# Start-up of the dense phase: first activation load split by tile, early weight fetches, an early square-root table load, and later waits for the constants

A Trainium2 kernel in raw Bass, reviewed for correctness before it was run.

## The reference

~~~python
import numpy as np
import jax
import jax.numpy as jnp
def _softmax(x, axis=-1):
    return jax.nn.softmax(x, axis=axis)
def _gelu(x):
    return jax.nn.gelu(x, approximate=True)
def _silu(x):
    return jax.nn.silu(x)
def _sigmoid(x):
    return jax.nn.sigmoid(x)
def _layernorm(x, axis=-1, eps=1e-05):
    m = jnp.mean(x, axis=axis, keepdims=True)
    v = jnp.var(x, axis=axis, keepdims=True)
    return (x - m) / jnp.sqrt(v + eps)
def _scatter_add(tgt, idx, src, axis=0):
    return tgt.at[idx].add(src)
def _segment_sum(src, seg, n):
    return jax.ops.segment_sum(src, seg, n)
kernel_name = 'mk_prb_d1_jaxref_r8_2254c7'
def setup_inputs(seed: int=0):
    np.random.seed(seed)
    _w = jnp.asarray
    def _L0_attn_setup():
        import jax, jax.numpy as jnp
        import numpy as np
        B, S, H = (1, 256, 512)
        NH = 32
        QK_NOPE, QK_ROPE, V_DIM = (128, 64, 128)
        Q_LORA, KV_LORA = (192, 64)
        EPS = 1e-06
        def _rms_norm(x, w):
            return x * jax.lax.rsqrt(jnp.mean(x * x, axis=-1, keepdims=True) + EPS) * w
        def _rope_cos_sin(seqlen, dim):
            freqs = 1.0 / 10000.0 ** (jnp.arange(0, dim, 2, dtype=jnp.float32) / dim)
            t = jnp.arange(seqlen, dtype=jnp.float32)
            ang = jnp.outer(t, freqs)
            return (jnp.cos(ang), jnp.sin(ang))
        def _apply_rope(x, cos, sin):
            x1 = x[..., 0::2]
            x2 = x[..., 1::2]
            r1 = x1 * cos - x2 * sin
            r2 = x1 * sin + x2 * cos
            return jnp.stack([r1, r2], axis=-1).reshape(x.shape)
        key = jax.random.key(seed)
        ks = jax.random.split(key, 7)
        s = 0.02
        return {'x': jax.random.normal(ks[0], (B, S, H), jnp.float32), 'wq_a': jax.random.normal(ks[1], (Q_LORA, H), jnp.float32) * s, 'q_norm_w': jnp.ones((Q_LORA,), jnp.float32), 'wq_b': jax.random.normal(ks[2], (NH * (QK_NOPE + QK_ROPE), Q_LORA), jnp.float32) * s, 'wkv_a': jax.random.normal(ks[3], (KV_LORA + QK_ROPE, H), jnp.float32) * s, 'kv_norm_w': jnp.ones((KV_LORA,), jnp.float32), 'wkv_b': jax.random.normal(ks[4], (NH * (QK_NOPE + V_DIM), KV_LORA), jnp.float32) * s, 'wo': jax.random.normal(ks[5], (H, NH * V_DIM), jnp.float32) * s}
    _L0_attn_in = _L0_attn_setup()
    def _L0_ffn_setup():
        import jax, jax.numpy as jnp
        import numpy as np
        M = 512
        K = 512
        def _make_2to4_mask(key, shape):
            scores = jax.random.normal(key, shape)
            g = scores.reshape(shape[0], shape[1] // 4, 4)
            rank = jnp.argsort(jnp.argsort(-jnp.abs(g), axis=-1), axis=-1)
            return (rank < 2).reshape(shape).astype(jnp.float32)
        key = jax.random.key(seed)
        k_x, k_w12, k_b12, k_w3, k_b3, k_m = jax.random.split(key, 6)
        x = jax.random.normal(k_x, (4, 256, K), dtype=jnp.float32)
        w12_dense = jax.random.normal(k_w12, (2 * M, K), dtype=jnp.float32) * (1.0 / np.sqrt(K))
        mask12 = _make_2to4_mask(k_m, (2 * M, K))
        w12 = w12_dense * mask12
        b12 = jax.random.normal(k_b12, (2 * M,), dtype=jnp.float32) * 0.01
        w3 = jax.random.normal(k_w3, (M, M), dtype=jnp.float32) * (1.0 / np.sqrt(M))
        b3 = jax.random.normal(k_b3, (M,), dtype=jnp.float32) * 0.01
        return {'x': x, 'w12': w12, 'b12': b12, 'w3': w3, 'b3': b3}
    _L0_ffn_in = _L0_ffn_setup()
    _d = {'L0_attn_x': _L0_attn_in['x'], 'L0_attn_wq_a': _L0_attn_in['wq_a'], 'L0_attn_q_norm_w': _L0_attn_in['q_norm_w'], 'L0_attn_wq_b': _L0_attn_in['wq_b'], 'L0_attn_wkv_a': _L0_attn_in['wkv_a'], 'L0_attn_kv_norm_w': _L0_attn_in['kv_norm_w'], 'L0_attn_wkv_b': _L0_attn_in['wkv_b'], 'L0_attn_wo': _L0_attn_in['wo'], 'L0_ffn_w12': _L0_ffn_in['w12'], 'L0_ffn_b12': _L0_ffn_in['b12'], 'L0_ffn_w3': _L0_ffn_in['w3'], 'L0_ffn_b3': _L0_ffn_in['b3']}
    _x0 = _d['L0_attn_x']
    _d['L0_attn_x'] = jax.random.normal(jax.random.fold_in(jax.random.key(seed), 1), (2, 1024, 512), dtype=_x0.dtype)
    del _x0
    return _d
def reference(L0_attn_x, L0_attn_wq_a, L0_attn_q_norm_w, L0_attn_wq_b, L0_attn_wkv_a, L0_attn_kv_norm_w, L0_attn_wkv_b, L0_attn_wo, L0_ffn_w12, L0_ffn_b12, L0_ffn_w3, L0_ffn_b3):
    def _L0_attn_ref(x, wq_a, q_norm_w, wq_b, wkv_a, kv_norm_w, wkv_b, wo):
        import jax, jax.numpy as jnp
        import numpy as np
        B, S, H = (1, 256, 512)
        NH = 32
        QK_NOPE, QK_ROPE, V_DIM = (128, 64, 128)
        Q_LORA, KV_LORA = (192, 64)
        EPS = 1e-06
        def _rms_norm(x, w):
            return x * jax.lax.rsqrt(jnp.mean(x * x, axis=-1, keepdims=True) + EPS) * w
        def _rope_cos_sin(seqlen, dim):
            freqs = 1.0 / 10000.0 ** (jnp.arange(0, dim, 2, dtype=jnp.float32) / dim)
            t = jnp.arange(seqlen, dtype=jnp.float32)
            ang = jnp.outer(t, freqs)
            return (jnp.cos(ang), jnp.sin(ang))
        def _apply_rope(x, cos, sin):
            x1 = x[..., 0::2]
            x2 = x[..., 1::2]
            r1 = x1 * cos - x2 * sin
            r2 = x1 * sin + x2 * cos
            return jnp.stack([r1, r2], axis=-1).reshape(x.shape)
        b, s, _ = x.shape
        cos, sin = _rope_cos_sin(s, QK_ROPE)
        q = _rms_norm(x @ wq_a.T, q_norm_w) @ wq_b.T
        q = q.reshape(b, s, NH, QK_NOPE + QK_ROPE)
        q_nope, q_pe = (q[..., :QK_NOPE], q[..., QK_NOPE:])
        q_pe = _apply_rope(q_pe, cos[None, :, None, :], sin[None, :, None, :])
        kv = x @ wkv_a.T
        kv_c, k_pe = (kv[..., :KV_LORA], kv[..., KV_LORA:])
        k_pe = _apply_rope(k_pe, cos[None, :, :], sin[None, :, :])
        kv_up = _rms_norm(kv_c, kv_norm_w) @ wkv_b.T
        kv_up = kv_up.reshape(b, s, NH, QK_NOPE + V_DIM)
        k_nope, v = (kv_up[..., :QK_NOPE], kv_up[..., QK_NOPE:])
        scale = 1.0 / jnp.sqrt(jnp.float32(QK_NOPE + QK_ROPE))
        scores = (jnp.einsum('bshd,bthd->bhst', q_nope, k_nope) + jnp.einsum('bshd,btd->bhst', q_pe, k_pe)) * scale
        causal = jnp.tril(jnp.ones((s, s), bool))
        scores = jnp.where(causal[None, None], scores, jnp.finfo(scores.dtype).min)
        probs = jax.nn.softmax(scores, axis=-1)
        out = jnp.einsum('bhst,bthd->bshd', probs, v).reshape(b, s, NH * V_DIM)
        return out @ wo.T
    def _L0_ffn_ref(x, w12, b12, w3, b3):
        import jax, jax.numpy as jnp
        import numpy as np
        M = 512
        K = 512
        def _make_2to4_mask(key, shape):
            scores = jax.random.normal(key, shape)
            g = scores.reshape(shape[0], shape[1] // 4, 4)
            rank = jnp.argsort(jnp.argsort(-jnp.abs(g), axis=-1), axis=-1)
            return (rank < 2).reshape(shape).astype(jnp.float32)
        x12 = jnp.einsum('bsk,mk->bsm', x, w12) + b12
        x1, x2 = jnp.split(x12, 2, axis=-1)
        x4 = jax.nn.silu(x1) * x2
        return jnp.einsum('bsm,nm->bsn', x4, w3) + b3
    x = L0_attn_x
    xn = _layernorm(x, axis=-1)
    x = x + _L0_attn_ref(xn, L0_attn_wq_a, L0_attn_q_norm_w, L0_attn_wq_b, L0_attn_wkv_a, L0_attn_kv_norm_w, L0_attn_wkv_b, L0_attn_wo) + _L0_ffn_ref(xn, L0_ffn_w12, L0_ffn_b12, L0_ffn_w3, L0_ffn_b3)
    return x
_drawn_inputs = setup_inputs
def setup_inputs(seed=0):
    import zlib
    import numpy as np
    out = dict(_drawn_inputs(seed))
    spreads = {'L0_attn_q_norm_w': (1.0, 0.6), 'L0_attn_kv_norm_w': (1.0, 0.6)}
    factors = {'L0_attn_wq_a': 8.0,
     'L0_attn_wq_b': 8.0,
     'L0_attn_wkv_a': 3.233,
     'L0_attn_wkv_b': 3.196,
     'L0_attn_wo': 3.264,
     'L0_ffn_b12': 8.0,
     'L0_ffn_b3': 6.118}
    for name, (base, spread) in spreads.items():
        noise = np.random.default_rng([zlib.crc32(name.encode()), seed]).standard_normal(out[name].shape)
        drawn = base * np.exp(spread * noise) if base else spread * noise
        out[name] = jnp.asarray(drawn.astype(out[name].dtype))
    for name, factor in factors.items():
        out[name] = (out[name] * factor).astype(out[name].dtype)
    return out
~~~

## The kernel before

This version passed the check below.

Parts that the change does not touch are left out, as marked.

~~~python
import numpy as np
from contextlib import ExitStack
import concourse.bass as bass
from concourse import mybir
from concourse.alu_op_type import AluOpType as ALU
ACT = mybir.ActivationFunctionType
AX = mybir.AxisListType
F32 = mybir.dt.float32
F32R = mybir.dt.float32r
F16 = mybir.dt.float16
BF16 = mybir.dt.bfloat16
P = 128
B, S, H = 2, 1024, 512
NH, NOPE, ROPE, VD = 32, 128, 64, 128
QL, KVL = 192, 64
FF = 512
TOK = B * S
NT = TOK // P
ST = S // P
KH = H // P
LAT = QL + KVL + ROPE
PAIRS = NH // 2
SCALE = 1.0 / float(np.sqrt(np.float32(NOPE + ROPE)))
LN_EPS, RMS_EPS = 1e-5, 1e-6
LAT_SPAN, ROPE_SPAN, LEN_EPS = 8.0, 256.0, 1e-30
O_SPAN, W_SPAN = 4096.0, 32768.0
ds = bass.ds
def dense(nc, io, scr, res):
    lat_hi, lat_lo, key_hi, key_lo, ch, cl, q_scale = (
        res[n] for n in ("lat_hi", "lat_lo", "key_hi", "key_lo", "ch", "cl", "q_scale"))
    TC = 4
    NCH = NT // TC
    MT = FF // P
    with ExitStack() as ctx:
        sb = lambda n, s, d: ctx.enter_context(nc.sbuf_tensor(n + "_sb", s, d))
        sem = lambda n: ctx.enter_context(nc.semaphore(n))
        banks = [ctx.enter_context(nc.psum_tensor(f"bank{i}", [P, 512], F32)) for i in range(8)]
        w12h, w12l = sb("w12h", [P, KH, 2 * FF], F32R), sb("w12l", [P, KH, 2 * FF], F32R)
        w3h, w3l = sb("w3h", [P, MT, H], F32R), sb("w3l", [P, MT, H], F32R)
        wlh, wll = sb("wlh", [P, KH, LAT], F32R), sb("wll", [P, KH, LAT], F32R)
        ident = sb("ident", [P, P], F32)
        b12 = sb("b12", [P, 2 * MT], F32)
        b3 = sb("b3", [P, H], F32)
        cos, sin = sb("cos_tok", [P, ST, ROPE // 2], F32), sb("sin_tok", [P, ST, ROPE // 2], F32)
        wcol = sb("wcol", [P, 4], F32)
        scl = sb("scl", [P, 4], F32)
        rope_sq, rope_len, rope_inv = sb("rope_sq", [P, 1], F32), sb("rope_len", [P, 1], F32), sb("rope_inv", [P, 1], F32)
        eps = sb("eps", [P, 3], F32)
        x, xn = sb("x", [P, TC, H], F32), sb("xn", [P, TC, H], F32)
        y = sb("y", [P, TC, H], F32)
        stage = y[:].rearrange("p t c -> p (t c)").rearrange("p (j c) -> p j c", j=2)
        st6, mv = sb("st6", [P, TC, 6], F32), sb("mv", [P, TC, 2], F32)
        fence = sb("fence", [P, 1], F32)
        sd, rsd = sb("sd", [P, TC], F32), sb("rsd", [P, TC], F32)
        xh, xl = sb("xh", [P, KH, TC * P], F32R), sb("xl", [P, KH, TC * P], F32R)
        lat = sb("lat", [P, TC, LAT], F32)
        junk = sb("junk", [P, TC, QL + KVL], BF16)
        ss, rms, rrms = sb("ss", [P, 2, TC], F32), sb("rms", [P, 2, TC], F32), sb("rrms", [P, 2, TC], F32)
        qn = sb("qn", [P, TC, 2 * P], F32)
        kn = sb("kn", [P, TC, KVL + ROPE + KVL], F32)
        rt = sb("rt", [P, 4, TC, ROPE // 2], F32)
        qkf = lat[:].rearrange("p t c -> p (t c)")[:, 0:8 * P].rearrange("p (j k c) -> p j k c", j=2, k=4)
        gate = sb("gate", [P, 2, 512], F32)
        hf = sb("hf", [P, 2, 512], F32)
        hh, hl = sb("hh", [P, MT, 512], F32R), sb("hl", [P, MT, 512], F32R)
        w_in, w_hi, w_lo = [sem("w_in0"), sem("w_in1")], sem("w_hi"), sem("w_lo")
        c_in, c_set, c_ready = sem("c_in"), sem("c_set"), sem("c_ready")
        x_in, y_init = sem("x_in"), sem("y_init")
        stats, mv_ready, sd_ready, rsd_ready, xn_ready = sem("stats"), sem("mv_ready"), sem("sd_ready"), sem("rsd_ready"), sem("xn_ready")
        xt_mm, xh_ready, xl_ready = sem("xt_mm"), sem("xh_ready"), sem("xl_ready")
        lat_mm, ss_ready, lat_ready, rms_ready, rrms_ready = sem("lat_mm"), sem("ss_ready"), sem("lat_ready"), sem("rms_ready"), sem("rrms_ready")
        qn_ready, cn_ready, c16_hi, rot_mul, rot_ready = sem("qn_ready"), sem("cn_ready"), sem("c16_hi"), sem("rot_mul"), sem("rot_ready")
        kt_mm, qkf_ready, qkh_ready, qkl_ready = sem("kt_mm"), sem("qkf_ready"), sem("qkh_ready"), sem("qkl_ready")
        up_mm, gate_ready, hf_ready, hh_ready, hl_ready = (
            sem(n) for n in ("up_mm", "gate_ready", "hf_ready", "hh_ready", "hl_ready"))
        down_mm, y_ready, y_out = sem("down_mm"), sem("y_ready"), sem("y_out")
        rope_in, sq_ready, len_ready, inv_ready, scl_ready = (
            sem(n) for n in ("rope_in", "sq_ready", "len_ready", "inv_ready", "scl_ready"))
        pieces = [("w12", k, 1, w12h, w12l) for k in range(KH)]
        pieces = [("w_lat", 0, 2, wlh, wll), ("w_lat", 2, 2, wlh, wll)] + pieces
        pieces += [("w3", 0, 2, w3h, w3l), ("w3", 2, 2, w3h, w3l)]
        NP = len(pieces)
        NORM_AT = 1
        TURN_AT = {1: (0, 1), 2: (2, 3)}
        SPLIT_AT = {1: (0, 1)}
        SPLIT_LAST = (2, 3)
        NP_LAT, NP_UP = 2, 2 + KH
        def staged(i):
            name, k, n, hi, lo = pieces[i]
            w = io[name].shape[2]
            return stage[:, i % 2, 0:n * w].rearrange("p (k c) -> p k c", k=n), hi[:, k:k + n, :], lo[:, k:k + n, :]
        block = ctx.enter_context(nc.Block())
        @block.sync
        def _(sp):
            sp.dma_start(x[:], io["x"][:, 0:TC, :]).then_inc(x_in, 16)
            sp.dma_start(ident[:], io["ident"]).then_inc(y_out, 16)
            sp.wait_ge(c_set, 1)
            for dst, src in ((b12[:], io["b12"]), (b3[:], io["b3"].broadcast_to([P, H])),
                             (cos[:], io["cos_tok"]), (sin[:], io["sin_tok"]), (wcol[0:KVL, 0:1], io["kvw"]),
                             (wcol[ROPE:P, 1:2], io["kvw"]), (wcol[:, 2:3], io["qnw0"]), (wcol[:, 3:4], io["qnw1"])):
                sp.dma_start(dst, src).then_inc(c_in, 16)
            for i in range(NP):
                if i >= 2:
                    sp.wait_ge(w_lo, i - 1)
                name, k, n, _, _ = pieces[i]
                sp.dma_start(staged(i)[0], io[name][:, k:k + n, :]).then_inc(w_in[i % 2], 16)
            sp.dma_start(gate[:], io["w_rope"]).then_inc(rope_in, 16)
            for n in range(NCH - 1):
                sp.wait_ge(xn_ready, TC * (n + 1))
                sp.wait_ge(y_init, n + 1)
                sp.dma_start(x[:], io["x"][:, ds(TC * n + TC, TC), :]).then_inc(x_in, 16)
                for t in range(TC):
                    sp.wait_ge(y_ready, TC * n + t + 1)
                    sp.dma_start(scr["y"][:, ds(TC * n + t, 1), :], y[:, t:t + 1, :]).then_inc(y_out, 16)
            for t in range(TC):
                sp.wait_ge(y_ready, TC * (NCH - 1) + t + 1)
                sp.dma_start(scr["y"][:, TC * (NCH - 1) + t, :], y[:, t, :]).then_inc(y_out, 16)
            sp.wait_ge(y_out, 16 * (NT + 1))
        @block.gpsimd
        def _(pool):
            pool.wait_ge(c_in, 16 * 8)
            half = ROPE // 2
            for n in range(NCH):
                pool.wait_ge(lat_ready, TC * (n + 1))
                c = cos[:, ds(TC * (n % 2), TC), :]
                s = sin[:, ds(TC * (n % 2), TC), :]
                ev, od = lat[:, :, LAT - ROPE:LAT - half], lat[:, :, LAT - half:LAT]
                nc.gpsimd.tensor_tensor(rt[:, 0], ev, c, ALU.mult)
                nc.gpsimd.tensor_tensor(rt[:, 1], od, s, ALU.mult)
                nc.gpsimd.tensor_tensor(rt[:, 2], ev, s, ALU.mult)
                nc.gpsimd.tensor_tensor(rt[:, 3], od, c, ALU.mult).then_inc(rot_mul, 1)
                pool.wait_ge(rot_mul, n + 1)
                nc.gpsimd.tensor_tensor(kn[:, :, KVL:KVL + half], rt[:, 0], rt[:, 1], ALU.subtract)
                nc.gpsimd.tensor_tensor(kn[:, :, KVL + half:KVL + ROPE], rt[:, 2], rt[:, 3],
                                        ALU.add).then_inc(rot_ready, 1)
                pool.wait_ge(w_lo, NP)
                pool.wait_ge(y_out, 16 * (TC * n + 1))
                for t in range(TC):
                    op = nc.gpsimd.tensor_tensor(y[:, t, :], x[:, t, :], b3[:], ALU.add)
                op.then_inc(y_init, 1)
        @block.scalar
        def _(act):
            def split_weights(i):
                act.wait_ge(w_in[i % 2], 16 * (i // 2 + 1))
                src, hi, _ = staged(i)
                nc.scalar.activation(hi, src, ACT.Copy).then_inc(w_hi, 1)
            def norm_root(n):
                act.wait_ge(mv_ready, TC * (n + 1))
                nc.scalar.activation(sd[:], mv[:, :, 1], ACT.Sqrt, bias=eps[:, 0:1]).then_inc(sd_ready, 1)
            def input_hi(n):
                for t in range(TC):
# ... lines 152 to 154 left out
            def latents(n):
# ... lines 156 to 162 left out
                act.wait_ge(ss_ready, TC * (n + 1))
                nc.scalar.activation(rms[:, 0, :], ss[:, 0, :], ACT.Sqrt, bias=eps[:, 1:2], scale=1.0 / QL)
                nc.scalar.activation(rms[:, 1, :], ss[:, 1, :], ACT.Sqrt, bias=eps[:, 1:2],
                                     scale=1.0 / KVL).then_inc(rms_ready, 1)
            def up_gate(n, m):
                act.wait_ge(up_mm, MT * n + m + 1)
                nc.scalar.activation(gate[:, m % 2, :], banks[4 + 2 * (m % 2)][:], ACT.Silu,
                                     bias=b12[:, m:m + 1]).then_inc(gate_ready, 1)
            def hidden_hi(n, m):
                act.wait_ge(hf_ready, MT * n + m + 1)
                nc.scalar.activation(hh[:, m, :], hf[:, m % 2, :], ACT.Copy).then_inc(hh_ready, 1)
            def latents_hi(n, tiles):
                for t in tiles:
                    act.wait_ge(kt_mm, TC * n + t + 1)
                    if t >= 2:
                        act.wait_ge(qkl_ready, TC * n + t - 1)
                    bank = banks[2 + t % 2]
                    for kind in range(4):
                        op = nc.scalar.activation(qkf[:, t % 2, kind, :], bank[:, kind * P:(kind + 1) * P],
                                                  ACT.Copy, scale=scl[:, kind:kind + 1])
                    op.then_inc(qkf_ready, 1)
                    act.wait_ge(qkf_ready, TC * n + t + 1)
                    at = ds(TC * P * n + t * P, P)
                    nc.scalar.activation(key_hi[:, :, at], qkf[:, t % 2, 0:2], ACT.Copy)
                    nc.scalar.activation(lat_hi[:, :, at], qkf[:, t % 2, 2:4], ACT.Copy).then_inc(qkh_ready, 1)
            def chunk(n, more):
                for m in range(MT):
                    up_gate(n, m)
                    if m >= 1:
                        hidden_hi(n, m - 1)
                    latents_hi(n, SPLIT_AT.get(m, ()))
                    if m == NORM_AT and more:
                        norm_root(n + 1)
                hidden_hi(n, MT - 1)
                if more:
                    input_hi(n + 1)
                latents_hi(n, SPLIT_LAST)
                if more:
                    act.wait_ge(qkl_ready, TC * (n + 1))
                    latents(n + 1)
            act.wait_ge(c_ready, 2)
            norm_root(0)
            for i in range(NP_LAT):
                split_weights(i)
            input_hi(0)
            for i in range(NP_LAT, NP_UP):
                split_weights(i)
            latents(0)
            for i in range(NP_UP, NP):
                split_weights(i)
            act.wait_ge(rope_in, 16)
            nc.scalar.activation(hf[:], gate[:], ACT.Square, accum_out=rope_sq[:]).then_inc(sq_ready, 1)
            act.wait_ge(sq_ready, 1)
            nc.scalar.activation(rope_len[:], rope_sq[:], ACT.Sqrt, bias=eps[:, 2:3], scale=float(H)).then_inc(len_ready, 1)
            act.wait_ge(scl_ready, 1)
            for n in range(NCH - 1):
                chunk(n, True)
            chunk(NCH - 1, False)
        @block.vector
        def _(dve):
            nc.vector.memset(wcol[:], 1.0).then_inc(c_set, 1)
            nc.vector.memset(eps[:, 0:1], LN_EPS)
            nc.vector.memset(eps[:, 1:2], RMS_EPS)
            nc.vector.memset(eps[:, 2:3], LEN_EPS)
            nc.vector.memset(scl[:, 0:2], LAT_SPAN)
            nc.vector.memset(ch[:, :, KVL:], 1.0)
            dve.wait_ge(c_in, 16 * 8)
            nc.vector.tensor_scalar(q_scale[:, 0:2], wcol[:, 0:2], -SCALE / LAT_SPAN, None, ALU.mult).then_inc(c_ready, 1)
            nc.vector.tensor_copy(scl[:, 2:4], wcol[:, 2:4]).then_inc(c_ready, 1)
            def split_weights(i):
                dve.wait_ge(w_hi, i + 1)
                src, hi, lo = staged(i)
                nc.vector.tensor_tensor(lo, src, hi.bitcast(F32), ALU.subtract).then_inc(w_lo, 1)
            def rope_scales():
                dve.wait_ge(len_ready, 1)
                nc.vector.reciprocal(rope_inv[:], rope_len[:]).then_inc(inv_ready, 1)
                nc.vector.tensor_scalar(q_scale[:, 2:3], rope_len[:], -SCALE / ROPE_SPAN, None, ALU.mult)
                for h, rows in ((0, slice(KVL, P)), (1, slice(0, ROPE))):
                    nc.vector.tensor_scalar(q_scale[rows, h:h + 1], rope_len[rows], -SCALE / ROPE_SPAN, None, ALU.mult)
                dve.wait_ge(inv_ready, 1)
                for h, rows in ((0, slice(KVL, P)), (1, slice(0, ROPE))):
                    op = nc.vector.tensor_scalar(scl[rows, h:h + 1], rope_inv[rows], ROPE_SPAN, None, ALU.mult)
                op.then_inc(scl_ready, 1)
            def layer_norm(n):
                dve.wait_ge(x_in, 16 * (n + 1))
                for t in range(TC):
                    nc.vector.bn_stats(st6[:, t, :], x[:, t, :]).then_inc(stats, 1)
                dve.wait_ge(stats, TC * (n + 1))
                nc.vector.memset(fence[:], 0.0)
                for t in range(TC):
                    nc.vector.bn_aggr(mv[:, t, :], st6[:, t, :]).then_inc(mv_ready, 1)
                dve.wait_ge(sd_ready, n + 1)
                nc.vector.reciprocal(rsd[:], sd[:]).then_inc(rsd_ready, 1)
                dve.wait_ge(rsd_ready, n + 1)
                for t in range(TC):
                    nc.vector.tensor_scalar(xn[:, t, :], x[:, t, :], mv[:, t, 0:1], rsd[:, t:t + 1],
                                            ALU.subtract, ALU.mult).then_inc(xn_ready, 1)
            def input_lo(n):
                for t in range(TC):
                    dve.wait_ge(xh_ready, TC * n + t + 1)
                    cols = slice(t * P, (t + 1) * P)
                    nc.vector.tensor_tensor(xl[:, :, cols], banks[t % 2][:].rearrange("p (k c) -> p k c", k=KH),
                                            xh[:, :, cols].bitcast(F32), ALU.subtract).then_inc(xl_ready, 1)
            def latents(n):
                dve.wait_ge(rms_ready, n + 1)
                nc.vector.reciprocal(rrms[:], rms[:]).then_inc(rrms_ready, 1)
                dve.wait_ge(rrms_ready, n + 1)
                for t in range(TC):
                    nc.vector.tensor_scalar(qn[:, t, 0:QL], lat[:, t, 0:QL], rrms[:, 0, t:t + 1], None, ALU.mult)
                    nc.vector.tensor_scalar(qn[:, t, QL:2 * P], lat[:, t, P:QL], rrms[:, 0, t:t + 1], None,
                                            ALU.mult).then_inc(qn_ready, 1)
                    for to in (0, KVL + ROPE):
                        op = nc.vector.tensor_scalar(kn[:, t, to:to + KVL], lat[:, t, QL:QL + KVL],
                                                     rrms[:, 1, t:t + 1], None, ALU.mult)
                    op.then_inc(cn_ready, 1)
                dve.wait_ge(cn_ready, TC * (n + 1))
                nc.vector.tensor_copy(ch[:, ds(TC * n, TC), 0:KVL], kn[:, :, 0:KVL]).then_inc(c16_hi, 1)
                dve.wait_ge(c16_hi, n + 1)
                nc.vector.tensor_tensor(cl[:, ds(TC * n, TC), :], kn[:, :, 0:KVL], ch[:, ds(TC * n, TC), 0:KVL],
                                        ALU.subtract)
            def hidden(n, m):
# ... lines 284 to 286 left out
                nc.vector.scalar_tensor_tensor(out=hf[:, m % 2, :], in0=banks[5 + 2 * (m % 2)][:],
                                               scalar=b12[:, MT + m:MT + m + 1], in1=gate[:, m % 2, :],
                                               op0=ALU.add, op1=ALU.mult).then_inc(hf_ready, 1)
            def hidden_lo(n, m):
                dve.wait_ge(hh_ready, MT * n + m + 1)
                nc.vector.tensor_tensor(hl[:, m, :], hf[:, m % 2, :], hh[:, m, :].bitcast(F32),
                                        ALU.subtract).then_inc(hl_ready, 1)
            def latents_lo(n, tiles):
                for t in tiles:
                    dve.wait_ge(qkh_ready, TC * n + t + 1)
                    at = ds(TC * P * n + t * P, P)
                    nc.vector.tensor_tensor(key_lo[:, :, at], qkf[:, t % 2, 0:2], key_hi[:, :, at], ALU.subtract)
                    nc.vector.tensor_tensor(lat_lo[:, :, at], qkf[:, t % 2, 2:3], lat_hi[:, 0:1, at].bitcast(F32),
                                            ALU.subtract)
                    nc.vector.tensor_tensor(lat_hi[64:P, 1, at], qkf[64:P, t % 2, 3], lat_hi[64:P, 1, at].bitcast(F32),
                                            ALU.subtract).then_inc(qkl_ready, 1)
            def chunk(n, more):
                latents(n)
                for m in range(MT):
                    hidden(n, m)
                    if m >= 1:
                        hidden_lo(n, m - 1)
                    latents_lo(n, SPLIT_AT.get(m, ()))
                    if m == NORM_AT and more:
                        layer_norm(n + 1)
                hidden_lo(n, MT - 1)
                if more:
                    input_lo(n + 1)
                latents_lo(n, SPLIT_LAST)
                dve.wait_ge(y_init, n + 1)
                for t in range(TC):
                    dve.wait_ge(down_mm, TC * n + t + 1)
                    nc.vector.tensor_tensor(y[:, t, :], banks[4 + t][:], y[:, t, :], ALU.add).then_inc(y_ready, 1)
            layer_norm(0)
            for i in range(NP_LAT):
                split_weights(i)
            input_lo(0)
            for i in range(NP_LAT, NP):
                split_weights(i)
            rope_scales()
            for n in range(NCH - 1):
                chunk(n, True)
            chunk(NCH - 1, False)
        @block.tensor
        def _(pe):
            def three(out, terms):
                n = len(terms)
                for i, (lh, ll, rh, rl) in enumerate(terms):
                    nc.tensor.matmul(out, lh, rh, start=(i == 0), stop=False)
                    nc.tensor.matmul(out, lh, rl, start=False, stop=False)
                    mm = nc.tensor.matmul(out, ll, rh, start=False, stop=(i == n - 1))
                return mm
            def turn_input(n):
                for t in range(TC):
                    pe.wait_ge(xn_ready, TC * n + t + 1)
                    if t >= 2:
                        pe.wait_ge(xl_ready, TC * n + t - 1)
                    for k in range(KH):
                        mm = nc.tensor.transpose(banks[t % 2][:, k * P:(k + 1) * P], xn[:, t, k * P:(k + 1) * P], ident[:])
                    mm.then_inc(xt_mm, 1)
            def latents(n, sums_before):
                for t in range(TC):
                    pe.wait_ge(xl_ready, TC * n + t + 1)
                    if t >= 2:
                        pe.wait_ge(lat_ready, TC * n + t - 1)
                    if t == TC - 1 and sums_before is not None:
                        pe.wait_ge(y_ready, sums_before)
                    cols = slice(t * P, (t + 1) * P)
                    three(banks[2 + t % 2][:, 0:LAT],
# ... lines 356 to 369 left out
            def chunk(n, more):
                pe.wait_ge(w_lo, NP_UP)
                for m in range(MT):
                    if m >= 2:
# ... lines 374 to 382 left out
                pe.wait_ge(hl_ready, MT * (n + 1))
                pe.wait_ge(w_lo, NP)
                for t in range(TC):
                    cols = slice(t * P, (t + 1) * P)
# ... lines 387 to 392 left out
            turn_input(0)
            pe.wait_ge(w_lo, NP_LAT)
            latents(0, None)
            for n in range(NCH - 1):
                chunk(n, True)
            chunk(NCH - 1, False)
def attention(nc, io, scr, res):
    lat_hi, lat_lo, key_hi, key_lo, ch, cl, q_scale, wo_out = (
        res[n] for n in ("lat_hi", "lat_lo", "key_hi", "key_lo", "ch", "cl", "q_scale", "wo_out"))
    BLK = 4
    HALF = S // 512
    WINS = B * PAIRS
    WIN = ST
    STEPS = WINS * WIN
    LAG = 5
    NHL, NPT, NPS = 4, 4, 5
    SLOT = KVL + 2
    SHORT, LONG = 0, 1
    with ExitStack() as ctx:
        sb = lambda n, s, d: ctx.enter_context(nc.sbuf_tensor(n + "_sb", s, d))
        sem = lambda n: ctx.enter_context(nc.semaphore(n))
        score_long = ctx.enter_context(nc.psum_tensor("score_long", [P, 4, 512], F32))
        score_short = ctx.enter_context(nc.psum_tensor("score_short", [P, 512], F32))
        flip = ctx.enter_context(nc.psum_tensor("flip", [P, 512], F32))
        acc = ctx.enter_context(nc.psum_tensor("acc", [P, 512], F32))
        proj = ctx.enter_context(nc.psum_tensor("proj", [P, 512], F32))
# ... lines 419 to 436 left out
        NCONST, const_in, cast_ready = 3, sem("const_in"), sem("cast_ready")
        w_in, wo_in = [sem("wq_in0"), sem("wq_in1")], sem("wo_in")
        absorb_mm, lat_ready, wh_ready, wl_ready = (sem(n) for n in ("absorb_mm", "wlat_ready", "wh_ready", "wl_ready"))
        vo_mm, wo_ready = sem("vo_mm"), sem("wo_ready")
# ... lines 441 to 458 left out
        PIECE = {0: (1, 3), 2: (2, 0), 4: (2, 1), 6: (2, 2)}
        PIECE_FIRST = {0: (1, 2), 1: (1, 3), 4: (2, 0), 5: (2, 1), 7: (2, 2)}
        HIGH = {1: (0, 1), 5: (2, 3)}
        HIGH_FIRST = {3: (0, 1), 6: (2, 3)}
        absorb_at, high_weights_at = lambda s: s % WIN == (2 if s < WIN else 3), lambda s: s % WIN == (3 if s < WIN else 4)
        def piece_at(s):
            ahead, place = (PIECE_FIRST if s < WIN else PIECE).get(s % WIN, (0, 0))
            pair = s // WIN + ahead
            return 4 * pair + place if ahead and pair < WINS else None
        def high_at(s):
            pair = s // WIN + 1
            return [4 * pair + n for n in (HIGH_FIRST if pair == 1 else HIGH).get(s % WIN, ())] if pair < WINS else []
        def new_pair(w):
            p = 1 if w == 0 else (w + 3) // 2 if w % 2 == 1 else PAIRS
            return p if p < PAIRS else None
        turned = lambda s: 16 * (s // NPT + 1)
        @block.sync
        def _(sp):
            def load_w(p):
                j = p % 2
                sp.dma_start(raw[j][:].rearrange("p h c -> p (h c)"), io["wqk"][:, p, :]).then_inc(w_in[j], 16)
                sp.dma_start(wf[j][:, :, KVL:KVL + 2 * ROPE], io["wqp"][:, p, :, :]).then_inc(w_in[j], 16)
            def load_wo(pair):
                heads = slice(2 * pair, 2 * pair + 2)
                sp.dma_start(wv[:], io["wv"][:, heads, :]).then_inc(wo_in, 16)
                sp.dma_start(wo[:], io["wo"][:, heads, :]).then_inc(wo_in, 16)
            def swap_halves(k):
                c = k % 2
# ... lines 487 to 502 left out
            for j, (dst, src) in enumerate(((ident, "ident"), (mask, "mask"))):
                sp.dma_start(dst[:], io[src]).then_inc(o_out[j], 16)
            for dst, src in ((sinT, "sinT"), (cosT, "cosT"), (kvw2, "kvw2")):
                sp.dma_start(dst[:], io[src]).then_inc(const_in, 16)
            load_wo(0)
            for k in range(2):
# ... lines 509 to 511 left out
            for s in range(STEPS):
# ... lines 513 to 517 left out
                p = new_pair(w)
                if u == (7 if w else 3) and p is not None and p + 2 < PAIRS:
                    sp.wait_ge(wl_ready, p + 1)
                    load_w(p + 2)
# ... lines 522 to 527 left out
        def _(pe):
            def absorb(p):
                j = p % 2
                pe.wait_ge(w_in[j], 32 * (p // 2 + 1))
                for t in range(2):
                    for h in range(2):
# ... lines 534 to 604 left out
            for s in range(STEPS + LAG):
# ... lines 606 to 624 left out
                if s < STEPS:
                    n = piece_at(s)
                    if n is not None:
                        pe.wait_ge(proj_out, n)
                        if n % 4 == 0:
# ... lines 630 to 633 left out
                    if absorb_at(s):
                        pe.wait_ge(proj_out, min(4 * (w + 2) + (1 if w else 0), 4 * WINS))
                        if w >= WINS - 2:
                            pe.wait_ge(wo_ready, w)
                        if new_pair(w) is not None:
                            absorb(new_pair(w))
                        output_weights(w)
        @block.scalar
        def _(act):
            def exp(s, kind):
# ... lines 644 to 646 left out
                nc.scalar.activation(prob[kind][:, s % 2, 0:width(s, kind)], score_of(s, kind), ACT.Exp,
                                     bias=shift[:, s % (2 * WIN), kind:kind + 1], scale=-1.0).then_inc(exp_ready[kind], 1)
            def high_long(s):
                if s >= NHL:
# ... lines 651 to 684 left out
            for s in range(STEPS):
# ... lines 686 to 691 left out
                n = piece_at(s)
                if n is not None:
                    if n >= 8:
                        act.wait_ge(ql_ready, n - 7)
# ... lines 696 to 700 left out
                if absorb_at(s):
                    act.wait_ge(vo_mm, w + 1)
                    if new_pair(w) is not None:
                        weights_latent(new_pair(w))
                    nc.scalar.activation(wo_out[:, w // 2, w % 2 * H // 2:(w % 2 + 1) * H // 2], of_out, ACT.Copy,
                                         scale=kvw2[:, 0:1]).then_inc(wo_ready, 1)
                if high_weights_at(s) and new_pair(w) is not None:
                    weights_high(new_pair(w))
            high_short(STEPS - 1)
        @block.gpsimd
        def _(pool):
# ... lines 712 to 727 left out
            for k in range(2, 2 * WINS):
# ... lines 729 to 733 left out
                pool.wait_ge(rot_in[c], 64 * (k // 2))
                nc.gpsimd.tensor_tensor(rot[:, c, :], rot[:, c, :], sinT[:, at], ALU.mult)
                for h in range(2):
                    op = nc.gpsimd.tensor_tensor(qf[:, c, h, :], qf[:, c, h, :], cosT[:, h, at], ALU.mult)
                op.then_inc(rot_mul, 1)
                pool.wait_ge(rot_mul, k - 1)
# ... lines 740 to 744 left out
        def _(dve):
# ... lines 746 to 763 left out
            def outputs(s):
# ... lines 765 to 773 left out
                nc.vector.tensor_tensor(
                    o[:, w % 2, :, h * KVL:(h + 1) * KVL].rearrange("p (a b) c -> p a b c", b=2)[:, two],
                    slots[:, :, :, 0:KVL], rtot[:].unsqueeze(3).broadcast_to([P, 2, 2, KVL]), ALU.mult).then_inc(o_ready, 1)
            for j, (to, of) in enumerate(((ident_b, ident), (mask_b, mask))):
                dve.wait_ge(o_out[j], 16)
# ... lines 779 to 781 left out
            for h in range(2):
                nc.vector.tensor_scalar(cosT[:, h, :], cosT[:, h, :], q_scale[:, h:h + 1], None, ALU.mult)
            nc.vector.tensor_scalar(sinT[:], sinT[:], q_scale[:, 2:3], None, ALU.mult).then_inc(tables_ready, 1)
            dve.wait_ge(tables_ready, 1)
            for c in range(HALF):
                at = slice(c * 512, (c + 1) * 512)
                dve.wait_ge(first_in[c], 64)
                nc.vector.tensor_tensor(rot[:, c, :], rot[:, c, :], sinT[:, at], ALU.mult)
                for h in range(2):
                    op = nc.vector.tensor_tensor(qf[:, c, h, :], qf[:, c, h, :], cosT[:, h, at], ALU.mult)
                op.then_inc(first_mul, 1)
                dve.wait_ge(first_mul, c + 1)
# ... lines 794 to 802 left out
            for s in range(STEPS + LAG):
# ... lines 804 to 810 left out
                if 1 <= s <= STEPS:
                    low_short(s - 1)
                    low_long(s - 1)
                if s < STEPS and s > 0 and high_weights_at(s - 1) and new_pair(w) is not None:
                    weights_low(new_pair(w))
def combine(nc, io, scr, wo_out):
    NR = NT // 2
    G = 2
    PG = PAIRS // G
    with ExitStack() as ctx:
        sb = lambda n, s, d: ctx.enter_context(nc.sbuf_tensor(n + "_sb", s, d))
        sem = lambda n: ctx.enter_context(nc.semaphore(n))
        acc = [ctx.enter_context(nc.psum_tensor(f"sum{i}", [P, 512], F32)) for i in range(2)]
        norm = ctx.enter_context(nc.psum_tensor("norm", [P, 512], F32))
        woh, wol = sb("woh", [P, PAIRS, H], F16), sb("wol", [P, PAIRS, H], F16)
        ones, eps = sb("ones", [P, P], F32), sb("eps3", [P, 1], F32)
        junk = sb("junk3", [P, PAIRS, H], BF16)
        sq, size, scale, inverse = sb("sq", [P, 1], F32), sb("size", [P, 1], F32), sb("scale", [P, 1], F32), sb("inverse", [P, 1], F32)
# ... lines 829 to 861 left out
        def _(pool):
# ... lines 863 to 867 left out
            for t in range(NT):
                pool.wait_ge(y_ready, t + 1)
                pool.dma_start(io["out"][:, t, :], y[:, t % 2, :]).then_inc(stored, 16)
                pool.wait_ge(stored, 16 * (t + 1))
                if t + 2 < NT:
# ... lines 873 to 894 left out
        def _(act):
# ... lines 896 to 905 left out
            act.wait_ge(norm_mm, 1)
            nc.scalar.activation(size[:], norm[:, 0:1], ACT.Sqrt, bias=eps[:], scale=1.0 / (W_SPAN * W_SPAN)).then_inc(size_ready, 1)
            act.wait_ge(scale_ready, 1)
            for p in range(PAIRS):
# ... lines 910 to 913 left out
        def _(dve):
            def low(t):
                for g in range(G):
                    dve.wait_ge(oh_ready, G * t + g + 1)
                    half = o_hl[:, t % 2, g, :]
                    nc.vector.scalar_tensor_tensor(out=half[:, PG * P:], in0=o[:, t % 2, g, :], scalar=O_SPAN,
                                                   in1=half[:, 0:PG * P], op0=ALU.mult, op1=ALU.subtract).then_inc(ol_ready, 1)
            nc.vector.memset(eps[:], LEN_EPS).then_inc(set_ready, 1)
            low(0)
            dve.wait_ge(size_ready, 1)
            nc.vector.reciprocal(inverse[:], size[:]).then_inc(scale_ready, 1)
            nc.vector.tensor_scalar(scale[:], size[:], 1.0 / O_SPAN, None, ALU.mult).then_inc(scale_ready, 1)
            for p in range(PAIRS):
                dve.wait_ge(woh_ready, p + 1)
                nc.vector.scalar_tensor_tensor(out=wol[:, p, :], in0=wo_out[:, p, :], scalar=inverse[:], in1=woh[:, p, :],
                                               op0=ALU.mult, op1=ALU.subtract).then_inc(wol_ready, 1)
            for t in range(NT):
                if t + 1 < NT:
# ... lines 932 to 935 left out
                nc.vector.scalar_tensor_tensor(out=y[:, t % 2, :], in0=acc[t % 2][:], scalar=scale[:], in1=y[:, t % 2, :],
                                               op0=ALU.mult, op1=ALU.add).then_inc(y_ready, 1)
def build(nc, io):
    scr = {n: nc.dram_tensor(n, s, F32, kind="Internal").ap() for n, s in (
        ("y", (P, NT, H)), ("o", (PAIRS, B, P, ST * P)))}
    with ExitStack() as ctx:
        with ExitStack() as inner:
            res = {n: inner.enter_context(nc.sbuf_tensor(n, s, d)) for n, s, d in (
                ("lat_hi", [P, 2, TOK], F32R), ("lat_lo", [P, 1, TOK], F32R), ("key_hi", [P, 2, TOK], F16),
                ("key_lo", [P, 2, TOK], F16), ("ch", [P, NT, KVL + 2], F16), ("cl", [P, NT, KVL], F16), ("q_scale", [P, 3], F32))}
            dense(nc, io, scr, res)
            res["wo_out"] = ctx.enter_context(nc.sbuf_tensor("wo_out", [P, PAIRS, H], F32, side="right"))
            attention(nc, io, scr, res)
        combine(nc, io, scr, res["wo_out"])
def _tables():
    half = ROPE // 2
# ... lines 952 to 958 left out
    tok = lambda a: np.ascontiguousarray(a.reshape(ST, P, half).transpose(1, 0, 2))
    future = np.arange(P)[None, :] > np.arange(P)[:, None]
    return {
        "cos_tok": tok(cos), "sin_tok": tok(sin),
# ... lines 963 to 999 left out
def kernel(**inputs):
# ... lines 1001 to 1004 left out
    io = {k: nc.dram_tensor(k, v.shape, mybir.dt.from_np(v.dtype), kind="ExternalInput").ap()
          for k, v in arrays.items()}
    io["out"] = nc.dram_tensor("out", (P, NT, H), F32, kind="ExternalOutput").ap()
    build(nc, io)
    r = _run(nc, [arrays], core_ids=[0])
    return r.results[0]["out"].transpose(1, 0, 2).reshape(B, S, H)
~~~

## The change

The change shortens the time before the dense phase's first useful work. The first chunk of `x` arrives as four DMAs with one semaphore each, so layer-norm statistics can begin on tile 0 while the rest is in flight. The first two weight pieces are queued ahead of the eight small constants. The scalar engine runs a throwaway `Sqrt` to bring in its table early, and the waits on the constants move behind the first layer norm on the vector engine and behind the first `input_hi` on the scalar engine.

~~~diff
--- before.py
+++ after.py
@@ -65,8 +65,10 @@
         hh, hl = sb("hh", [P, MT, 512], F32R), sb("hl", [P, MT, 512], F32R)
         w_in, w_hi, w_lo = [sem("w_in0"), sem("w_in1")], sem("w_hi"), sem("w_lo")
         c_in, c_set, c_ready = sem("c_in"), sem("c_set"), sem("c_ready")
         x_in, y_init = sem("x_in"), sem("y_init")
+        warm = sb("warm", [P, 1], F32)
+        x_first = [sem(f"x_first{t}") for t in range(TC)]
         stats, mv_ready, sd_ready, rsd_ready, xn_ready = sem("stats"), sem("mv_ready"), sem("sd_ready"), sem("rsd_ready"), sem("xn_ready")
         xt_mm, xh_ready, xl_ready = sem("xt_mm"), sem("xh_ready"), sem("xl_ready")
         lat_mm, ss_ready, lat_ready, rms_ready, rrms_ready = sem("lat_mm"), sem("ss_ready"), sem("lat_ready"), sem("rms_ready"), sem("rrms_ready")
         qn_ready, cn_ready, c16_hi, rot_mul, rot_ready = sem("qn_ready"), sem("cn_ready"), sem("c16_hi"), sem("rot_mul"), sem("rot_ready")
@@ -91,20 +93,24 @@
             return stage[:, i % 2, 0:n * w].rearrange("p (k c) -> p k c", k=n), hi[:, k:k + n, :], lo[:, k:k + n, :]
         block = ctx.enter_context(nc.Block())
         @block.sync
         def _(sp):
-            sp.dma_start(x[:], io["x"][:, 0:TC, :]).then_inc(x_in, 16)
+            def load_weights(i):
+                name, k, n, _, _ = pieces[i]
+                sp.dma_start(staged(i)[0], io[name][:, k:k + n, :]).then_inc(w_in[i % 2], 16)
+            for t in range(TC):
+                sp.dma_start(x[:, t, :], io["x"][:, t, :]).then_inc(x_first[t], 16)
             sp.dma_start(ident[:], io["ident"]).then_inc(y_out, 16)
+            for i in range(2):
+                load_weights(i)
             sp.wait_ge(c_set, 1)
             for dst, src in ((b12[:], io["b12"]), (b3[:], io["b3"].broadcast_to([P, H])),
                              (cos[:], io["cos_tok"]), (sin[:], io["sin_tok"]), (wcol[0:KVL, 0:1], io["kvw"]),
                              (wcol[ROPE:P, 1:2], io["kvw"]), (wcol[:, 2:3], io["qnw0"]), (wcol[:, 3:4], io["qnw1"])):
                 sp.dma_start(dst, src).then_inc(c_in, 16)
-            for i in range(NP):
-                if i >= 2:
-                    sp.wait_ge(w_lo, i - 1)
-                name, k, n, _, _ = pieces[i]
-                sp.dma_start(staged(i)[0], io[name][:, k:k + n, :]).then_inc(w_in[i % 2], 16)
+            for i in range(2, NP):
+                sp.wait_ge(w_lo, i - 1)
+                load_weights(i)
             sp.dma_start(gate[:], io["w_rope"]).then_inc(rope_in, 16)
             for n in range(NCH - 1):
                 sp.wait_ge(xn_ready, TC * (n + 1))
                 sp.wait_ge(y_init, n + 1)
@@ -199,13 +205,15 @@
                 latents_hi(n, SPLIT_LAST)
                 if more:
                     act.wait_ge(qkl_ready, TC * (n + 1))
                     latents(n + 1)
-            act.wait_ge(c_ready, 2)
+            act.wait_ge(c_set, 1)
+            nc.scalar.activation(warm[:], eps[:, 0:1], ACT.Sqrt, bias=eps[:, 0:1])
             norm_root(0)
             for i in range(NP_LAT):
                 split_weights(i)
             input_hi(0)
+            act.wait_ge(c_ready, 2)
             for i in range(NP_LAT, NP_UP):
                 split_weights(i)
             latents(0)
             for i in range(NP_UP, NP):
@@ -219,17 +227,14 @@
                 chunk(n, True)
             chunk(NCH - 1, False)
         @block.vector
         def _(dve):
-            nc.vector.memset(wcol[:], 1.0).then_inc(c_set, 1)
+            nc.vector.memset(wcol[:], 1.0)
             nc.vector.memset(eps[:, 0:1], LN_EPS)
             nc.vector.memset(eps[:, 1:2], RMS_EPS)
-            nc.vector.memset(eps[:, 2:3], LEN_EPS)
+            nc.vector.memset(eps[:, 2:3], LEN_EPS).then_inc(c_set, 1)
             nc.vector.memset(scl[:, 0:2], LAT_SPAN)
             nc.vector.memset(ch[:, :, KVL:], 1.0)
-            dve.wait_ge(c_in, 16 * 8)
-            nc.vector.tensor_scalar(q_scale[:, 0:2], wcol[:, 0:2], -SCALE / LAT_SPAN, None, ALU.mult).then_inc(c_ready, 1)
-            nc.vector.tensor_copy(scl[:, 2:4], wcol[:, 2:4]).then_inc(c_ready, 1)
             def split_weights(i):
                 dve.wait_ge(w_hi, i + 1)
                 src, hi, lo = staged(i)
                 nc.vector.tensor_tensor(lo, src, hi.bitcast(F32), ALU.subtract).then_inc(w_lo, 1)
@@ -243,10 +248,13 @@
                 for h, rows in ((0, slice(KVL, P)), (1, slice(0, ROPE))):
                     op = nc.vector.tensor_scalar(scl[rows, h:h + 1], rope_inv[rows], ROPE_SPAN, None, ALU.mult)
                 op.then_inc(scl_ready, 1)
             def layer_norm(n):
-                dve.wait_ge(x_in, 16 * (n + 1))
-                for t in range(TC):
+                if n >= 1:
+                    dve.wait_ge(x_in, 16 * n)
+                for t in range(TC):
+                    if n == 0:
+                        dve.wait_ge(x_first[t], 16)
                     nc.vector.bn_stats(st6[:, t, :], x[:, t, :]).then_inc(stats, 1)
                 dve.wait_ge(stats, TC * (n + 1))
                 nc.vector.memset(fence[:], 0.0)
                 for t in range(TC):
@@ -317,8 +325,11 @@
                 for t in range(TC):
                     dve.wait_ge(down_mm, TC * n + t + 1)
                     nc.vector.tensor_tensor(y[:, t, :], banks[4 + t][:], y[:, t, :], ALU.add).then_inc(y_ready, 1)
             layer_norm(0)
+            dve.wait_ge(c_in, 16 * 8)
+            nc.vector.tensor_scalar(q_scale[:, 0:2], wcol[:, 0:2], -SCALE / LAT_SPAN, None, ALU.mult).then_inc(c_ready, 1)
+            nc.vector.tensor_copy(scl[:, 2:4], wcol[:, 2:4]).then_inc(c_ready, 1)
             for i in range(NP_LAT):
                 split_weights(i)
             input_lo(0)
             for i in range(NP_LAT, NP):
~~~

## The check

The check is the build for the chip, then a run in the instruction-level simulator with its race detector on. The run must end, and the outputs must be finite and agree with the reference within bounds. The ways it can end:

A. it passes
B. a data race: two accesses to the same memory (SBUF, PSUM or DRAM) that nothing orders, a PSUM bank conflict among them
C. a semaphore race: a wait that different increments can meet, or an increment or clear that is not ordered with a wait and can change what the wait sees
D. deadlock or hang: instructions wait on each other for ever, whether the build finds the cycle, the simulator stops, or the run times out
E. NaN or inf turns up in an output or on the way
F. wrong values: finite, but they differ from the reference by more than the check allows
G. a read of memory that was never written or still holds another tile's data, or an access out of bounds
H. the build refuses the kernel: no space, an operand or instruction that the hardware rules do not allow, or a check of the builder such as low-precision accumulation
I. the chip stops the program with an error

## The review, before the run

**Constants and `c_set`.** The increment moves from the `wcol` memset to the third `eps` memset. Sync still needs the `wcol` memset finished before its DMAs write `wcol`. That memset is earlier on the same in-order engine, so the later increment covers it. The old kernel already relied on this: the `eps` memsets carried no increment and ACT reached them through `c_ready`. The scalar engine now does `act.wait_ge(c_set, 1)` before the warm-up and `norm_root(0)`. Both read only `eps[:, 0:1]`, which is written by then.

**What the old `c_in` wait protected.**
- `b12` is read by `up_gate` on ACT, after `act.wait_ge(c_ready, 2)`, and by `hidden` on DVE, after its own `c_in` wait.
- `b3`, `cos` and `sin` are read by the pool, which has its own `pool.wait_ge(c_in, 16 * 8)`.
- `wcol` is read only by the two moved DVE instructions, directly after the moved wait.
- `scl` is first read in `latents_hi`, after `c_ready` and `scl_ready`.
- On ACT, `norm_root(0)`, `split_weights(0..1)` and `input_hi(0)` use none of these.

**`x` and its semaphores.** Each `x_first[t]` gets one increment of 16 and one wait of 16. `x_in` now counts only chunks 1 to 3, and `dve.wait_ge(x_in, 16 * n)` expects 16, 32 and 48, which matches. Load n+1 is issued after `xn_ready >= 4(n+1)`, so layer norm n has already consumed its own load. Two `x_in` loads are never in flight together. The overwrite of `x` also waits for `y_init`, the pool's read. The pool's read is ordered after all four first loads through `xn_ready`, the transposes, `xl_ready` and `lat_ready`.

**Staging (`y`).** Pieces 0 and 1 go to different halves: 640 floats each, of 1024. Nothing touches `y` before them. Piece 2 reuses half 0 after `w_lo >= 1`, and each later piece waits `w_lo >= i-1` as before. The `w_in` counts are unchanged.

**Deadlock.**
- DVE sets `c_set` before any wait.
- Layer norm 0 needs `x_first` and `sd_ready`; ACT needs only `c_set` and `mv_ready` for that.
- DVE then waits for `c_in`, which sync issues with nothing but `c_set` ahead of it.
- `c_ready` is raised before DVE's `split_weights(0)`, so ACT's wait after `input_hi(0)` is met.
- `input_hi(0)` needs PE tiles 2 and 3, which need `xl_ready` from `input_lo(0)`. That needs `w_hi` 1 and 2, which ACT raised earlier, and `xh_ready` for tiles 0 and 1, which ACT raises before it waits for tiles 2 and 3.
- Sync's wait for `w_lo >= 1` follows the constants. No cycle exists.

**Space and limits.** By declared sizes, dense with the resident tensors uses about 191 KB per partition. The Trainium skill's SBUF page gives about 208 KiB usable on trn2, so 4 more bytes fit. Dense holds 48 semaphores by count, against the 256 on the core, of which some are reserved.

**`warm`.** It is written once and never read. Its value is sqrt(2e-5), which is finite.

**Numerics.** The values and arithmetic are the same; only the timing changes.

**Least trusted: `ident`.** Its DMA increments `y_out`. The old order delayed `xn_ready` until all constants had landed. Now `xn_ready` depends only on `x_first`, and those loads are queued before `ident`. The shown PE code has no wait for it, but the lines just before `turn_input(0)` are left out. Keeping `ident` off `c_in` and counting it in `16 * (NT + 1)` suggests a dedicated `y_out >= 16` wait there. Attention does the same thing with `o_out[j]` and an explicit wait.

Chances: A 90%, B 4%, C 1%, D 1%, E 0.5%, F 0.5%, G 2%, H 0.7%, I 0.3%.

Forecast: A.

## The result

The version passed the check.

## An earlier try

An earlier version of this change failed with a data race:

~~~text
RaceCondition: Single-core race (core 0)
WRITE(sd_sb) without proper synchronization with prior op WRITE(sd_sb) which is Activation instruction #1, but this WRITE is only synchronized with Activation instructions through #0.
Prior Instruction I-186 : ACT Activation wait:S[c_set]>=1 out=[dt.float32@sd_sb_set:[[4, 128], [1, 1]]] in=[dt.float32@eps_sb_set:[[3, 128], [1, 1]], dt.float32@eps_sb_set:[[3, 128], [1, 1]], 1, 0] func=ActivationFunctionType.Sqrt 
Current Instruction I-188 : ACT Activation wait:S[mv_ready]>=4 out=[dt.float32@sd_sb_set:[[4, 128], [1, 4]]] in=[dt.float32@mv_sb_set+1:[[8, 128], [2, 4]], dt.float32@eps_sb_set:[[3, 128], [1, 1]], 1, 0] func=ActivationFunctionType.Sqrt  update:S[sd_ready]++1
~~~

From that version to this one:

~~~diff
--- before.py
+++ after.py
@@ -60,18 +60,19 @@
         kn = sb("kn", [P, TC, KVL + ROPE + KVL], F32)
         rt = sb("rt", [P, 4, TC, ROPE // 2], F32)
         qkf = lat[:].rearrange("p t c -> p (t c)")[:, 0:8 * P].rearrange("p (j k c) -> p j k c", j=2, k=4)
         gate = sb("gate", [P, 2, 512], F32)
         hf = sb("hf", [P, 2, 512], F32)
         hh, hl = sb("hh", [P, MT, 512], F32R), sb("hl", [P, MT, 512], F32R)
         w_in, w_hi, w_lo = [sem("w_in0"), sem("w_in1")], sem("w_hi"), sem("w_lo")
         c_in, c_set, c_ready = sem("c_in"), sem("c_set"), sem("c_ready")
         x_in, y_init = sem("x_in"), sem("y_init")
+        warm = sb("warm", [P, 1], F32)
         x_first = [sem(f"x_first{t}") for t in range(TC)]
         stats, mv_ready, sd_ready, rsd_ready, xn_ready = sem("stats"), sem("mv_ready"), sem("sd_ready"), sem("rsd_ready"), sem("xn_ready")
         xt_mm, xh_ready, xl_ready = sem("xt_mm"), sem("xh_ready"), sem("xl_ready")
         lat_mm, ss_ready, lat_ready, rms_ready, rrms_ready = sem("lat_mm"), sem("ss_ready"), sem("lat_ready"), sem("rms_ready"), sem("rrms_ready")
         qn_ready, cn_ready, c16_hi, rot_mul, rot_ready = sem("qn_ready"), sem("cn_ready"), sem("c16_hi"), sem("rot_mul"), sem("rot_ready")
         kt_mm, qkf_ready, qkh_ready, qkl_ready = sem("kt_mm"), sem("qkf_ready"), sem("qkh_ready"), sem("qkl_ready")
         up_mm, gate_ready, hf_ready, hh_ready, hl_ready = (
             sem(n) for n in ("up_mm", "gate_ready", "hf_ready", "hh_ready", "hl_ready"))
         down_mm, y_ready, y_out = sem("down_mm"), sem("y_ready"), sem("y_out")
@@ -199,49 +200,46 @@
                     if m == NORM_AT and more:
                         norm_root(n + 1)
                 hidden_hi(n, MT - 1)
                 if more:
                     input_hi(n + 1)
                 latents_hi(n, SPLIT_LAST)
                 if more:
                     act.wait_ge(qkl_ready, TC * (n + 1))
                     latents(n + 1)
-            act.wait_ge(c_ready, 2)
             act.wait_ge(c_set, 1)
-            nc.scalar.activation(sd[:, 0:1], eps[:, 0:1], ACT.Sqrt, bias=eps[:, 0:1])
+            nc.scalar.activation(warm[:], eps[:, 0:1], ACT.Sqrt, bias=eps[:, 0:1])
             norm_root(0)
             for i in range(NP_LAT):
                 split_weights(i)
             input_hi(0)
+            act.wait_ge(c_ready, 2)
             for i in range(NP_LAT, NP_UP):
                 split_weights(i)
             latents(0)
             for i in range(NP_UP, NP):
                 split_weights(i)
             act.wait_ge(rope_in, 16)
             nc.scalar.activation(hf[:], gate[:], ACT.Square, accum_out=rope_sq[:]).then_inc(sq_ready, 1)
             act.wait_ge(sq_ready, 1)
             nc.scalar.activation(rope_len[:], rope_sq[:], ACT.Sqrt, bias=eps[:, 2:3], scale=float(H)).then_inc(len_ready, 1)
             act.wait_ge(scl_ready, 1)
             for n in range(NCH - 1):
                 chunk(n, True)
             chunk(NCH - 1, False)
         @block.vector
         def _(dve):
-            nc.vector.memset(wcol[:], 1.0).then_inc(c_set, 1)
+            nc.vector.memset(wcol[:], 1.0)
             nc.vector.memset(eps[:, 0:1], LN_EPS)
             nc.vector.memset(eps[:, 1:2], RMS_EPS)
-            nc.vector.memset(eps[:, 2:3], LEN_EPS)
+            nc.vector.memset(eps[:, 2:3], LEN_EPS).then_inc(c_set, 1)
             nc.vector.memset(scl[:, 0:2], LAT_SPAN)
             nc.vector.memset(ch[:, :, KVL:], 1.0)
-            dve.wait_ge(c_in, 16 * 8)
-            nc.vector.tensor_scalar(q_scale[:, 0:2], wcol[:, 0:2], -SCALE / LAT_SPAN, None, ALU.mult).then_inc(c_ready, 1)
-            nc.vector.tensor_copy(scl[:, 2:4], wcol[:, 2:4]).then_inc(c_ready, 1)
             def split_weights(i):
                 dve.wait_ge(w_hi, i + 1)
                 src, hi, lo = staged(i)
                 nc.vector.tensor_tensor(lo, src, hi.bitcast(F32), ALU.subtract).then_inc(w_lo, 1)
             def rope_scales():
                 dve.wait_ge(len_ready, 1)
                 nc.vector.reciprocal(rope_inv[:], rope_len[:]).then_inc(inv_ready, 1)
                 nc.vector.tensor_scalar(q_scale[:, 2:3], rope_len[:], -SCALE / ROPE_SPAN, None, ALU.mult)
                 for h, rows in ((0, slice(KVL, P)), (1, slice(0, ROPE))):
@@ -322,18 +320,21 @@
                 hidden_lo(n, MT - 1)
                 if more:
                     input_lo(n + 1)
                 latents_lo(n, SPLIT_LAST)
                 dve.wait_ge(y_init, n + 1)
                 for t in range(TC):
                     dve.wait_ge(down_mm, TC * n + t + 1)
                     nc.vector.tensor_tensor(y[:, t, :], banks[4 + t][:], y[:, t, :], ALU.add).then_inc(y_ready, 1)
             layer_norm(0)
+            dve.wait_ge(c_in, 16 * 8)
+            nc.vector.tensor_scalar(q_scale[:, 0:2], wcol[:, 0:2], -SCALE / LAT_SPAN, None, ALU.mult).then_inc(c_ready, 1)
+            nc.vector.tensor_copy(scl[:, 2:4], wcol[:, 2:4]).then_inc(c_ready, 1)
             for i in range(NP_LAT):
                 split_weights(i)
             input_lo(0)
             for i in range(NP_LAT, NP):
                 split_weights(i)
             rope_scales()
             for n in range(NCH - 1):
                 chunk(n, True)
             chunk(NCH - 1, False)
~~~

## Which parts matter

Each of these was run through the same check:

- the change without its part at lines 102 to 203 (from `for i in range(NP):`) of the kernel before: failed with a data race ("RaceCondition: Single-core race (core 0) / WRITE(y_sb) without proper synchronization with prior op WRITE(y_sb) that updates w_in0 to 16, but this WRITE only waited on w_in0 >= 0. Both are SDMA packets (numbered per (queue, engine) ring, over the whole run, in the order their producers registered them): prior is packets on HWDGE queue of SP (qSPDynamicHW) engines 0,1,2,3,4,5,6,7,8,9,10,11,12,13,14,15 (#5 on engine 0); current is packets on HWDGE queue of SP (qSPDynamicHW) engines 0,1,2,3,4,5,6,7,8,9,10,11,12,13,14,15 (#15 on engine 0): same ring (engine ")
- the change without its part at lines 223 to 231 (from `nc.vector.memset(wcol[:], 1.0).then_inc(c_set, 1)`) of the kernel before: failed with a data race ("RaceCondition: Single-core race (core 0) / READ(eps_sb) without proper synchronization with prior op WRITE(eps_sb) which is DVE instruction #2, but this READ is only synchronized with DVE instructions through #1. / Prior Instruction I-530 : DVE Memset out=[dt.float32@eps_sb_set:[[3, 128], [1, 1]]] mode=Const constant=925353388 ")

## Why

**The warm-up's output tile.** The warm-up writes a tile of its own: `nc.scalar.activation(warm[:], eps[:, 0:1], ACT.Sqrt, bias=eps[:, 0:1])`. The earlier try wrote `sd[:, 0:1]` instead and failed. `norm_root(0)` writes all of `sd` on the same engine, but its only wait is `mv_ready >= 4`. The vector engine raises that without having waited on the warm-up. The detector reported two unordered writes of `sd_sb`, so program order on ACT alone did not satisfy it. Later writes of `sd` do have a chain: `norm_root(n)` raises `sd_ready`, DVE waits for it, and only afterwards raises `mv_ready` for the next chunk.

**`c_set`.** The increment now sits on `nc.vector.memset(eps[:, 2:3], LEN_EPS).then_inc(c_set, 1)`, the fourth DVE instruction. One wait therefore covers the `wcol` memset, which the sync DMAs overwrite, and `eps[:, 0:1]`, which ACT reads. With the vector part left out, the increment stays on the first memset. That run failed with a read of `eps_sb` synchronized "only" through DVE instruction #1, while the write was #2. The constant in the message, 925353388, is the bit pattern of 1e-5, so the write is the `LN_EPS` memset.

**The first two weight pieces.** `for i in range(2):` issues pieces 0 and 1, and `for i in range(2, NP):` issues the rest behind `sp.wait_ge(w_lo, i - 1)`. With the old loop kept, pieces 0 and 1 are fetched twice, and the run failed with a race on `y_sb`. The packet numbers fit: four `x` loads are #0 to #3, `ident` #4, pieces 0 and 1 are #5 and #6, the eight constants #7 to #14, and the second fetch of piece 0 is #15. The message names #5 and #15.

**Order of the waits.** The part just described also reaches line 203, the early `act.wait_ge(c_ready, 2)`. By the code, that wait ahead of `norm_root(0)` would not go with the moved constants. ACT would stand at `c_ready` before raising `sd_ready`. DVE would stand at `sd_ready` inside `layer_norm(0)`, before raising `c_ready`. The run ended on the race first, so this hang was not run on its own.

**`x_in`.** It now counts three loads, and `dve.wait_ge(x_in, 16 * n)` asks for 16, 32 and 48. Had `16 * (n + 1)` stayed, `layer_norm(1)` would wait for 32. Sync, in trip 0, would have issued one load and would be waiting for `y_ready`, which DVE raises later in the same chunk. That would hang (not run).

**The first tiles.** Each `x_first[t]` gets one increment of 16 and one wait of 16, so no partial count of one load can pass for another. Pieces 0 and 1 likewise use different `w_in` semaphores.

**Not settled.** The line that orders PE's use of `ident` is not in the printed code; the pass shows only that the detector found nothing there. No run shown measures whether the start-up is faster.

## On a chip

The pass says nothing of the time gained: the Trainium skill's ScalarE page on activation LUTs puts a table switch at about 2.7 µs and says the compiler back end places the load before an activation that needs it. Whether the throwaway `Sqrt` moves that load off the critical path is for a profile on the chip; no run shown measures it.

## The review in hindsight

The forecast was right. The deciding step was checking `c_set` against both its users, sync and ACT. Of the two ACT instructions it says: "Both read only `eps[:, 0:1]`, which is written by then." That holds for the constants; `norm_root(0)` also reads `mv`, behind `mv_ready`. The run with the vector part left out failed on exactly that tile.

The deadlock walk also held, in particular that `norm_root(0)` on ACT needs "only `c_set` and `mv_ready`".

One gap is real. Of `warm` the review says "It is written once and never read", and that paragraph adds only its value, which is finite. It did not say why the tile has to be separate. Comparing the warm-up with `norm_root`, which writes `sd` behind `mv_ready` alone, would have shown that a reused `sd` leaves two ACT writes unordered, which is how the earlier try failed. The staging paragraph likewise did not name the double fetch that the new loop bound prevents.

Ranking `ident` as the least trusted place was reasonable, since the lines just before `turn_input(0)` are left out. No run shown failed there.

## What to carry to other kernels

When a throwaway instruction is added to warm an engine, give its output a tile nobody else writes: the race detector did not take program order on one engine as ordering two writes. When a consumer is moved ahead of an old wait, list every tile it reads and check, for each engine or DMA that writes one, that a wait still ahead of the consumer covers the last such write; an increment one memset before the write it had to cover was enough to fail. When the first trips of a loop are hoisted, start the loop after them, or, as here, the same buffer is fetched twice with no wait on the first fetch between.
